# A change to a kernel

A Trainium2 kernel in Tile for eight cores. Each change is traced through the code before it is run; then its result is given, and at the end why.

## The inputs

From the reference program:

~~~python
kernel_name = 'mk_metaformer_d1_conv_nhwc128_9d13c5'
~~~

The reference program's inputs, by name, type and shape, before any split over the cores:

~~~text
x: bfloat16 [4, 256, 128, 128]
L0_conv_wq: bfloat16 [256, 256]
L0_conv_wk: bfloat16 [256, 256]
L0_conv_wv: bfloat16 [256, 256]
L0_conv_wo: bfloat16 [256, 256]
L0_conv_rq: bfloat16 [16, 16, 128, 128]
L0_conv_rk: bfloat16 [16, 16, 128, 128]
L0_conv_rv: bfloat16 [16, 16, 128, 128]
L0_conv_Gq: bfloat16 [16, 1, 1, 1]
L0_conv_Gk: bfloat16 [16, 1, 1, 1]
L0_conv_Gv1: bfloat16 [16, 1, 1, 1]
L0_conv_Gv2: bfloat16 [16, 1, 1, 1]
L0_ffn_gate_w: bfloat16 [64, 128]
L0_ffn_gate_b: bfloat16 [64]
L0_ffn_weight1: bfloat16 [64, 129, 512]
L0_ffn_weight2: bfloat16 [64, 513, 128]
~~~

## The kernel

This version passes the check below. Parts that the changes do not touch are left out, as marked.

~~~python
import concourse.bass as bass
from concourse import mybir
from concourse.masks import make_identity
dt = mybir.dt
AF = mybir.ActivationFunctionType
ALU = mybir.AluOpType
AX = mybir.AxisListType
GROUPS = [list(range(8))]
CORES = ("core_a", "core_b", "hbm")
def input_shard_spec():
    return {
        "x": (None, None, CORES, None),
        "L0_conv_rq": (None, CORES, None, None),
        "L0_conv_rk": (None, CORES, None, None),
        "L0_conv_rv": (None, CORES, None, None),
        "L0_conv_Gq": (CORES, None, None, None),
        "L0_conv_Gk": (CORES, None, None, None),
        "L0_ffn_weight1": (CORES, None, None),
        "L0_ffn_weight2": (CORES, None, None),
    }
def kernel(tc, ins, outs):
    nc = tc.nc
    f32, bf16 = dt.float32, dt.bfloat16
    x = ins["x"]
    out = outs[0]
    ACT, DVE, POOL, PE, SP = nc.scalar, nc.vector, nc.gpsimd, nc.tensor, nc.sync
    rcq = [[nc.dram_tensor(f"rcq{u}_{h}", [8, 2, 16, 1024], bf16) for h in range(2)] for u in range(8)]
    rcvv = [nc.dram_tensor(f"rcvv{u}", [8, 128, 384], bf16) for u in range(8)]
    abd = [nc.dram_tensor(f"abd{k}", [4, 8, 32, 512], bf16) for k in range(8)]
    crd = [nc.dram_tensor(f"crd{n}", [8, 128, 20], f32) for n in range(4)]
    ord_ = [nc.dram_tensor(f"ord{n}", [8, 8, 128], f32) for n in range(4)]
    def coll(stream, out_ap, in_ap, rearrange=None, repeat=None, ns=15000, sizes=None):
        with tc.collective(replica_groups=GROUPS, shared_outs=[out_ap], sems=1, stream=stream) as cc:
            (recv,) = cc.sems
            inc = cc.remote_dma_broadcast_einops(out_ap, in_ap, remote_sem=recv, rearrange=rearrange, repeat=repeat, sizes=sizes)
            cc.wait_inc(recv, inc, acquire=[out_ap], expected_ns=ns)
    from contextlib import ExitStack
    top = ExitStack()
    cst = top.enter_context(tc.sbuf_pool(name="cst", bufs=1))
    ident = cst.tile([128, 128], bf16, name="ident")
    make_identity(nc, ident[:])
    ACT.preload_act_table_set("natural_log_exp_and_others")
    main = ExitStack()
    big = main.enter_context(tc.sbuf_pool(name="big", bufs=1))
    wk = main.enter_context(tc.sbuf_pool(name="wk", bufs=1))
    ps = main.enter_context(tc.psum_pool(name="ps", bufs=1))
    def WK(tag, bufs, shape, dtype):
        return wk.tile(shape, dtype, tag=tag, bufs=bufs, name=tag)
    HOT = ("nb", "mx", "rz", "rzb", "m28", "df8", "var8", "rs8", "st8")
    def SM(shape, dtype, name):
        return wk.tile(shape, dtype, tag="sm_" + name, bufs=2 if name in HOT else 1, name=name)
    def MISC(shape, dtype, name):
        return ps.tile(shape, dtype, tag="misc", bufs=2, name=name)
    def ACC(name):
        return ps.tile([128, 512], f32, tag="acc", bufs=2, name=name)
    def XT(u, eng=None):
        n, gb = u // 2, u % 2
        xt = WK("xt", 1, [128, 2, 8, 128], bf16)
        (eng or ACT).dma_start(xt[:], x[n, :, :, :].rearrange("(k p) g j -> p k g j", p=128)[:, :, 8 * gb:8 * gb + 8, :])
        return xt
    xts = {0: XT(0, SP)}
    wT = {}
    for nm in ("wq", "wk", "wv", "wo"):
        raw = WK("xr", 1, [128, 2, 256], bf16)
        SP.dma_start(raw[:], ins["L0_conv_" + nm][:, :].rearrange("(m p) c -> p m c", p=128))
        wt = cst.tile([128, 2, 256], bf16, name=nm + "T")
        for kh in range(2):
# ... lines 68 to 77 left out
    gv1 = cst.tile([128, 16], f32, name="gv1")
    gv1b = cst.tile([128, 16], bf16, name="gv1b")
    SP.dma_start(gv1b[:], ins["L0_conv_Gv1"][:, :, :, :].rearrange("a b c d -> (a b c d)").partition_broadcast(128))
    DVE.tensor_copy(gv1[:], gv1b[:])
    vs = big.tile([128, 8, 8, 48], bf16, name="vs")
    POOL.memset(vs[:, :, :, 16:32], 0.0)
    def ln_a(st, rows, eps):
        m2 = SM([128, rows], f32, f"m2{rows}")
        df = SM([128, rows], f32, f"df{rows}")
        var = SM([128, rows], f32, f"var{rows}")
        rs = SM([128, rows], f32, f"rs{rows}")
# ... lines 89 to 97 left out
    def ln_b(p, neg):
        m2, rs = p
        if neg:
            DVE.scalar_tensor_tensor(m2[:], m2[:], -0.5, rs[:], op0=ALU.mult, op1=ALU.mult)
        else:
            DVE.tensor_scalar(m2[:], m2[:], 0.5, None, op0=ALU.mult)
    def ln_params(st, rows, eps, neg):
        p = ln_a(st, rows, eps)
        ln_b(p, neg)
        return p
    PS = {}
    def pre_stats(u, part):
        v3 = xts[u][:].rearrange("p k g j -> p (k g) j")
        if part == 0:
            PS[u] = dict(st=SM([128, 16, 6], f32, "st16"))
        st = PS[u]["st"]
        for r in range(8 * part, 8 * part + 8):
            DVE.bn_stats(st[:, r, :], v3[:, r, :])
        if part == 1:
            PS[u]["mr"] = ln_params(st, 16, 1e-6, False)
    def pre_apply(u, part):
        v3 = xts[u][:].rearrange("p k g j -> p (k g) j")
        mean, rs = PS[u]["mr"]
        for r in range(8 * part, 8 * part + 8):
            DVE.tensor_scalar(v3[:, r, :], v3[:, r, :], mean[:, r:r + 1], rs[:, r:r + 1], op0=ALU.subtract, op1=ALU.mult)
# ... lines 123 to 136 left out
    def pre_v(u, g2):
        xt = xts[u]
        pv = MISC([128, 2, 256], f32, "pv")
        for gg in range(2):
            for kh in range(2):
                PE.matmul(pv[:, gg, :], xt[:, kh, 2 * g2 + gg, :], wT["wv"][:, kh, :], start=kh == 0, stop=kh == 1)
        for gg in range(2):
            o = vs[:, :, 2 * g2 + gg, :].rearrange("w d (h c) -> w d h c", c=16)[:, :, 0:3:2, :]
            i0 = pv[:, gg, :].rearrange("w (d h c) -> w d h c", d=8, h=2)
            i1 = gv1[:].rearrange("w (d h) -> w d h", h=2).unsqueeze(3).to_broadcast([128, 8, 2, 16])
            DVE.tensor_tensor(o, i0, i1, ALU.mult)
    def pre_send(u):
        coll("v", rcvv[u][:, :, :], vs[:].rearrange("w d g c -> w d (g c)"), rearrange="R P S F -> S R P F")
    def pre_ln(u):
        for part in range(2):
            pre_stats(u, part)
        for part in range(2):
            pre_apply(u, part)
    def pre_all(u):
        pre_ln(u)
        for i in range(8):
            pre_conv(u, i)
        for i in range(4):
            pre_v(u, i)
        pre_send(u)
    pre_all(0)
    xts[1] = XT(1, SP)
    gsc_b = cst.tile([128, 2], bf16, name="gsc_b")
    gsc = cst.tile([128, 2], f32, name="gsc")
# ... lines 166 to 170 left out
    for k in range(2):
        t1 = big.tile([128, 4, 4, 8, 32], bf16, tag=f"T1_{k}", bufs=1, name=f"T1_{k}")
        t2 = big.tile([128, 2, 2, 4, 8, 32], bf16, tag=f"T2_{k}", bufs=1, name=f"T2_{k}")
# ... lines 174 to 176 left out
    Rh = [big.tile([128, 2, 32, 128], bf16, tag=f"R{h}", bufs=1, name=f"R{h}") for h in range(2)]
# ... lines 178 to 192 left out
    gv2b = cst.tile([128, 1], bf16, name="gv2b")
    gv2 = cst.tile([128, 1], f32, name="gv2")
    ACT.dma_start(gv2b[:], ins["L0_conv_Gv2"][:, 0, 0, :].unsqueeze(1).to_broadcast([16, 8, 1]))
    DVE.tensor_copy(gv2[:], gv2b[:])
    rvT = big.tile([128, 128, 48], bf16, name="rvT")
# ... lines 198 to 215 left out
    gwT = cst.tile([128, 64], bf16, name="gwT")
    gwr = cst.tile([64, 128], bf16, name="gwr")
# ... lines 218 to 221 left out
    gbb = cst.tile([128, 1], bf16, name="gbb")
    gb_ = cst.tile([128, 1], f32, name="gb_")
# ... lines 224 to 226 left out
    pm16 = cst.tile([128, 1], f32, name="pm16")
# ... lines 228 to 230 left out
    def load_v(u):
        vt = big.tile([128, 8, 8, 48], bf16, tag="vt", bufs=1, name="vt")
        SP.dma_start(vt[:].rearrange("w s g c -> w s (g c)"), rcvv[u][:, :, :].rearrange("s w f -> w s f"))
        vts[u] = vt
    def loads(k):
        u, h = k // 2, k % 2
        rq = rcq[u][h]
        T1, T2 = Tb[k % 2]
        K1 = big.tile([128, 8, 128], bf16, tag="K1", bufs=2, name="K1")
        K1r = WK("K1r", 1, [128, 4, 8, 32], bf16)
        SP.dma_start(K1r[:].rearrange("p a b c -> p (a b c)"), rq[:, 1, :, :])
        K1s[k] = (K1, K1r)
        for i in range(8):
            SP.dma_start(
                T1[16 * i:16 * i + 16, i % 4, :, :, :].rearrange("p a b c -> p (a b c)"),
                rq[i, 0, :, :])
        rt2 = rq[:, :, :, :].rearrange("i a c f -> (a c) i f")
        for rt in range(2):
            for jin in range(2):
                p0 = 64 * rt + 32 * jin
                for jp in range(2):
                    f0 = (2 * jp + jin) * 256
                    SP.dma_start(
                        T2[p0:p0 + 32, jp, jin, :, :, :].rearrange("p i g j -> p i (g j)"),
                        rt2[:, 4 * rt:4 * rt + 4, f0:f0 + 256],
                    )
    def k1copy(k):
        K1, K1r = K1s[k]
        DVE.tensor_copy(K1[:].rearrange("p g (a b) -> p a g b", a=4), K1r[:])
    nbs = {}
    def scores(k, jgb):
# ... lines 262 to 264 left out
        if jgb == 0:
            Es[k] = big.tile([128, 8, 2, 16, 32], bf16, tag="E", bufs=3, name="E")
            nbs[k] = SM([128, 1], f32, "nb")
        E, nb = Es[k], nbs[k]
        sc = ps.tile([128, 2, 512], f32, tag="sc", bufs=2, name="sc")
# ... lines 270 to 295 left out
    def zsum(k):
        E = Es[k]
        rz = SM([128, 2, 32], f32, "rz")
        rzb = SM([128, 2, 32], bf16, "rzb")
        for rt in range(2):
            pz = ACC("pz")
            for jgb in range(8):
                PE.matmul(pz[:], ident[:], E[:, jgb, rt, :, :].rearrange("w a b -> w (a b)"), start=jgb == 0, stop=jgb == 7)
            DVE.tensor_reduce(rz[:, rt, :], pz[:].rearrange("w (a i) -> w i a", a=16), axis=AX.X, op=ALU.add)
        DVE.reciprocal(rz[:], rz[:])
        DVE.tensor_copy(rzb[:], rz[:])
        rzs[k] = rzb
    def norm(k, rt):
        E = Es[k]
        DVE.tensor_tensor(E[:, :, rt, :, :], E[:, :, rt, :, :],
                          rzs[k][:, rt, :].unsqueeze(1).unsqueeze(1).to_broadcast([128, 8, 16, 32]), ALU.mult)
    def ab_tile(u, q):
        vt = vts[u]
        E2 = (Es[2 * u], Es[2 * u + 1])
        if q == 0:
            ABs[u] = WK("ab", 1, [128, 8, 512], bf16)
        AB = ABs[u]
        if q < 4:
            ic = q
            pa = ACC("pa")
            for h in range(2):
                for il in range(2):
                    i = 2 * ic + il
                    ev = E2[h][:, :, i // 4, :, :].rearrange("w jb (a b) ig -> w a jb b ig", a=4)
                    for g2 in range(2):
                        for t in range(4):
                            g8 = 4 * g2 + t
                            PE.matmul(
                                pa[32 * t:32 * t + 32, il * 256 + g2 * 128: il * 256 + (g2 + 1) * 128].rearrange("p (a b c) -> p a b c", a=4, b=8),
                                vt[:, i, g8, 16 * h:16 * h + 32],
                                ev[:, :, :, :, (i % 4) * 8 + g8],
                                start=h == 0 and il == 0 and g2 == 0, stop=h == 1, skip_group_check=True,
                                tile_position=(0, 32 * t),
                            )
            ABC(AB[:, 2 * ic:2 * ic + 2, 0:256], pa[:].rearrange("p (a b) -> p a b", a=2))
        else:
            jc = q - 4
            pb = ACC("pb")
            for h in range(2):
                for jl in range(8):
                    jg = 8 * jc + jl
                    for jq in range(4):
                        PE.matmul(
                            pb[32 * jq:32 * jq + 32, jl * 64:(jl + 1) * 64].rearrange("p (r i) -> p r i", r=2),
                            rvT[:, 32 * jq + jg, 16 * h:16 * h + 32],
                            E2[h][:, jg // 4, :, 4 * jq + jg % 4, :],
                            start=h == 0 and jl == 0, stop=h == 1, skip_group_check=True,
                            tile_position=(0, 32 * jq),
                        )
            ABC(AB[:, :, 256:512].rearrange("p i (j g) -> p i j g", g=8)[:, :, 8 * jc:8 * jc + 8, :],
                pb[:].rearrange("p (j i g) -> p i j g", j=8, i=8))
        if q == 7:
            coll("ab", abd[u][:, :, :, :], AB[:], rearrange="R (t c) S F -> S t R c F", ns=12000, sizes={"t": 4})
    abc_n = [0]
    def ABC(o, i):
        abc_n[0] += 1
        if abc_n[0] % 2:
            ACT.activation(o, i, AF.Copy)
        else:
            DVE.tensor_copy(o, i)
    trs = {}
    def tx(u, m, gh):
        tr = WK("tr", 2, [128, 8, 4, 128], bf16)
        coll("t", tr[:], P[u][m][:, 4 * gh:4 * gh + 4, :], repeat="R p g j -> S p R g j")
        trs[u, m, gh] = tr
    def put(u, m, gh):
        n, gb = u // 2, u % 2
        ov = out[n, m * 128:(m + 1) * 128, :, :].rearrange("p (r q) j -> p r q j", r=8)[:, :, 8 * gb + 4 * gh:8 * gb + 4 * gh + 4, :]
        SP.dma_start(ov, trs[u, m, gh][:])
    P = {}
    def ldx(u, m):
        n, gb = u // 2, u % 2
        xr = WK("xr", 1, [128, 8, 128], bf16)
        ACT.dma_start(xr[:], x[n, m * 128:(m + 1) * 128, 8 * gb:8 * gb + 8, :])
        P[u][("xr", m)] = xr
    def post_load(u):
        n, gb = u // 2, u % 2
        if gb == 0:
            lgs[n] = big.tile([128, 2048], f32, tag="lg", bufs=1, name="lg")
        P[u] = {}
        ldx(u, 0)
        ABr = WK("ab", 1, [128, 2, 4, 512], bf16)
        for k in range(2):
            ACT.dma_start(ABr[:, k, :, :], abd[u][:, 4 * k:4 * k + 4, :, :].rearrange("t s c f -> (s c) t f"))
        P[u]["ab"] = ABr
    def wo(u, m, gh):
        p = P[u]
        if gh == 0:
            p[m] = WK("tb", 2, [128, 8, 128], bf16)
        xr, ABr, tb = p[("xr", m)], p["ab"], p[m]
        pw = MISC([128, 4, 128], f32, "pw")
        PE.matmul(pw[:].rearrange("p a b -> p (a b)"), ident[:], xr[:, 4 * gh:4 * gh + 4, :].rearrange("p a b -> p (a b)"),
                  start=True, stop=False)
        for k in range(2):
            PE.matmul(pw[:], wT["wo"][:, k, m * 128:(m + 1) * 128], ABr[:, k, :, gh * 128:(gh + 1) * 128], start=False, stop=False)
        for k in range(2):
            PE.matmul(
                pw[:].rearrange("p g (q j) -> p g q j", q=4), wT["wo"][:, k, m * 128:(m + 1) * 128],
                ABr[:, k, :, 256:512].rearrange("p q (j g) -> p g q j", g=8)[:, 4 * gh:4 * gh + 4, :, :],
                start=False, stop=k == 1)
        ACT.activation(tb[:, 4 * gh:4 * gh + 4, :], pw[:], AF.Copy)
        if (m, gh) == (0, 1):
            ldx(u, 1)
    def pstats(u, m):
        st = SM([128, 8, 6], f32, "st8")
        for r in range(8):
            DVE.bn_stats(st[:, r, :], P[u][m][:, r, :])
        P[u][("mr", m)] = ln_a(st, 8, 1e-5)
    def papply(u, m):
        ln_b(P[u][("mr", m)], True)
        nm, rs = P[u][("mr", m)]
        ln = WK("ln", 2, [128, 8, 128], bf16)
        for r in range(8):
            ACT.activation(ln[:, r, :], P[u][m][:, r, :], AF.Identity, scale=rs[:, r:r + 1], bias=nm[:, r:r + 1])
        P[u][("ln", m)] = ln
    def gate(u, m, gq):
        ln = P[u][("ln", m)]
        lT = WK("lT", 2, [128, 512], bf16)
        pt = MISC([128, 4, 128], bf16, "pt")
        for a in range(4):
            PE.transpose(pt[:, a, :], ln[:, 4 * gq + a, :], ident[:])
        DVE.tensor_copy(lT[:], pt[:].rearrange("p a b -> p (a b)"))
        P[u][("lT", m, gq)] = lT
    def gate2(u, m, gq):
        lg = lgs[u // 2]
        lT = P[u][("lT", m, gq)]
        pl = MISC([128, 512], f32, "pl")
        PE.matmul(pl[64 * m:64 * m + 64, :], gwT[:], lT[:], start=True, stop=True, tile_position=(0, 64 * m))
        c0 = (u % 2) * 1024 + gq * 512
        ACT.activation(lg[64 * m:64 * m + 64, c0:c0 + 512], pl[64 * m:64 * m + 64, :], AF.Identity, bias=gb_[64 * m:64 * m + 64, :])
    def cand(n):
        lg = lgs[n]
        meta = SM([128, 20], f32, "meta")
        ix = SM([128, 8], dt.uint32, "ix")
        DVE.max(meta[:, 0:8], lg[:])
        DVE.max_index(ix[:], meta[:, 0:8], lg[:])
        ng = SM([128, 1], f32, "ng")
        DVE.tensor_scalar(ng[:], meta[:, 0:1], -1.0, None, op0=ALU.mult)
        se = SM([128, 2], f32, "se")
        for z in range(2):
            junk = WK("xr", 1, [128, 1024], bf16)
            ACT.activation(junk[:], lg[:, 1024 * z:1024 * z + 1024], AF.Exp, bias=ng[:], accum_out=se[:, z:z + 1])
        DVE.tensor_tensor(meta[:, 16:17], se[:, 0:1], se[:, 1:2], ALU.add)
        lo = SM([128, 8], dt.uint32, "lo")
        hi = SM([128, 8], dt.uint32, "hi")
        DVE.tensor_scalar(lo[:], ix[:], 127, None, op0=ALU.bitwise_and)
        DVE.tensor_scalar(hi[:], ix[:], 7, None, op0=ALU.logical_shift_right)
        lof = SM([128, 8], f32, "lof")
        hif = SM([128, 8], f32, "hif")
        DVE.tensor_copy(lof[:], lo[:])
        DVE.tensor_copy(hif[:], hi[:])
        tmp = SM([128, 8], f32, "tmp")
        DVE.tensor_scalar(tmp[:], pm16[:].to_broadcast([128, 8]), 1024.0, None, op0=ALU.mult)
        DVE.tensor_tensor(tmp[:], tmp[:], hif[:], ALU.add)
        DVE.scalar_tensor_tensor(meta[:, 8:16], lof[:], 128.0, tmp[:], op0=ALU.mult, op1=ALU.add)
        DVE.memset(meta[:, 17:20], 0.0)
        coll("cand", crd[n][:, :, :], meta[:], repeat="R p f -> S R p f", ns=8000)
    io = cst.tile([128, 128], f32, name="io")
    POOL.iota(io[:], [[1, 128]], base=0, channel_multiplier=0, allow_small_or_imprecise_dtypes=True)
    toks = cst.tile([128, 4, 4], f32, name="toks")
    prob = cst.tile([128, 4, 4], f32, name="prob")
    lms = {}
    def cand_load(n):
        lm = W[n]["lm"]
        for hf in range(2):
            SP.dma_start(lm[64 * hf:64 * hf + 64, :, :], crd[n][:, :, :].rearrange("r (m e) f -> e (r m) f", m=2))
    def merge(n):
        lm, Lc, Tk = W[n]["lm"], W[n]["Lc"], W[n]["Tk"]
        DVE.tensor_copy(Lc[:].rearrange("p (a k) -> p a k", k=8), lm[:, :, 0:8])
        for r in range(8):
            DVE.tensor_scalar(Tk[:, 16 * r:16 * r + 16].rearrange("p (a k) -> p a k", k=8), lm[:, 2 * r:2 * r + 2, 8:16],
                              16.0 * r, None, op0=ALU.add)
        v8 = SM([128, 8], f32, "v8")
        pos = SM([128, 8], dt.uint32, "pos")
        posf = SM([128, 8], f32, "posf")
        DVE.max(v8[:], Lc[:])
        DVE.max_index(pos[:], v8[:], Lc[:])
        DVE.tensor_copy(posf[:], pos[:])
        ngm = SM([128, 1], f32, "ngm")
        DVE.tensor_scalar(ngm[:], v8[:, 0:1], -1.0, None, op0=ALU.mult)
        ew = SM([128, 16], f32, "ew")
        ACT.activation(ew[:], lm[:, :, 0], AF.Exp, bias=ngm[:])
        p8 = SM([128, 8], f32, "p8")
        ACT.activation(p8[:], v8[:], AF.Exp, bias=ngm[:])
        tot = SM([128, 1], f32, "tot")
        DVE.scalar_tensor_tensor(ew[:], ew[:], 1.0, lm[:, :, 16], op0=ALU.mult, op1=ALU.mult, accum_out=tot[:])
        DVE.reciprocal(tot[:], tot[:])
        t8 = SM([128, 8], f32, "t8")
        for k in range(8):
            DVE.scalar_tensor_tensor(Lc[:], io[:], posf[:, k:k + 1], Tk[:], op0=ALU.is_equal, op1=ALU.mult, accum_out=t8[:, k:k + 1])
        for hf in range(2):
            q = slice(64 * hf, 64 * hf + 64)
            DVE.tensor_copy(toks[q, n, :], t8[q, hf::2])
            DVE.tensor_scalar(prob[q, n, :], p8[q, hf::2], tot[q, :], None, op0=ALU.mult)
    W = {}
    def ffn_weights():
        i1, i2 = ins["L0_ffn_weight1"], ins["L0_ffn_weight2"]
        w1 = big.tile([128, 8, 512], bf16, tag="T1_0", bufs=1, name="w1")
        w2 = big.tile([128, 8, 4, 128], bf16, tag="T2_0", bufs=1, name="w2")
        w1b = big.tile([1, 8, 640], bf16, tag="R0", bufs=1, name="w1b")
        SP.dma_start(w1[:], i1[:, 0:128, :].rearrange("e d h -> d e h"))
        for e in range(8):
            SP.dma_start(w2[:, e, :, :], i2[e, 0:512, :].rearrange("(c p) o -> p c o", p=128))
        SP.dma_start(w1b[:, :, 0:512], i1[:, 128:129, :].rearrange("e d h -> d e h"))
        SP.dma_start(w1b[:, :, 512:640], i2[:, 512:513, :].rearrange("e d o -> d e o"))
        W.update(w1=w1, w2=w2, w1b=w1b)
    ones = cst.tile([1, 1], bf16, name="ones")
    DVE.memset(ones[:], 1.0)
    onec = cst.tile([128, 1], bf16, name="onec")
    DVE.memset(onec[:], 1.0)
    pmask = cst.tile([128, 8], bf16, name="pmask")
    pid = nc.vector.partition_id()
    eall = ident[:, 0:64]
    pm2 = cst.tile([128, 64], bf16, name="pm2")
    DVE.tensor_tensor(pm2[:], ident[:, 0:64], ident[:, 64:128], ALU.add)
    DVE.tensor_copy(pmask[:], pm2[:, bass.ds(pid * 8, 8)])
    F = {}
    def fbuf(n):
        return big.tile([128, 4096], bf16, tag="T1_1" if n % 2 == 0 else "T2_1", bufs=1, name=f"fb{n}")
    def consts():
        c = big.tile([128, 8192], bf16, tag="R1", bufs=1, name="fc")
        for n in range(4):
            o = 384 + 1664 * n
            W[n] = dict(
                lm=c[:, o:o + 640].bitcast(f32).rearrange("p (a b) -> p a b", b=20),
                Lc=c[:, o + 640:o + 896].bitcast(f32), Tk=c[:, o + 896:o + 1152].bitcast(f32),
                osb=c[:, o + 1152:o + 1408].bitcast(f32), o8=c[0:8, o + 1408:o + 1664].bitcast(f32))
        idf = c[:, 0:256].bitcast(f32)
        make_identity(nc, idf)
        tri = c[:, 256:384]
        POOL.memset(tri, 1.0)
        POOL.affine_select(tri, tri, pattern=[[1, 128]], compare_op=ALU.is_gt, fill=0.0, base=0, channel_multiplier=-1)
        W.update(idf=idf, tri=tri)
    def rows_of(n):
        return out[:, :, :, :].rearrange("n o i j -> (n o i) j")
    def f1a(n):
        fb = fbuf(n)
        Tr = fb[:, 0:512].rearrange("p (c d) -> p c d", c=4)
        F[n] = dict(fb=fb, Tr=Tr)
        gii = SM([128, 4], dt.uint32, "gii")
        DVE.tensor_scalar(gii[:], toks[:, n, :], 32768.0 * n, None, op0=ALU.add)
        for c in range(4):
            POOL.indirect_dma_start(out=Tr[:, c, :], out_offset=None, in_=rows_of(n),
                                    in_offset=bass.IndirectOffsetOnAxis(ap=gii[:, c:c + 1], axis=0))
        trow = ACC("trow")
        for c in range(4):
            PE.transpose(trow[:, 128 * c:128 * c + 128], toks[:, n, c:c + 1].to_broadcast([128, 128]), W["idf"])
        eq = fb[:, 512:2560].rearrange("p (c d) -> p c d", c=4)
        for c in range(4):
            DVE.tensor_scalar(eq[:, c, :], trow[:], toks[:, n, c:c + 1], None, op0=ALU.is_equal)
        eqd = fb[:, 2560:3072].rearrange("p (c d) -> p c d", c=4)
        for c in range(4):
            DVE.tensor_tensor(eqd[:, c, :], eq[:, c, 128 * c:128 * c + 128], W["tri"], ALU.mult)
        pcnt = ACC("pcnt")
        for d in range(4):
            for c in range(d + 1):
                PE.matmul(pcnt[:, d:d + 1], eq[:, c, 128 * d:128 * d + 128] if c < d else eqd[:, d, :], onec[:],
                          start=d == 0 and c == 0, stop=c == d, skip_group_check=True)
        si = SM([128, 4], f32, "si")
        sii = SM([128, 4], dt.uint32, f"sii{n}")
        DVE.scalar_tensor_tensor(si[:], pcnt[:, 0:4], 262144.0, toks[:, n, :], op0=ALU.mult, op1=ALU.add)
        DVE.tensor_scalar(sii[:], si[:], 32768.0 * n, None, op0=ALU.add)
        F[n].update(eq=eq, sii=sii)
    def f1b(n):
        fb, Tr = F[n]["fb"], F[n]["Tr"]
        st = SM([128, 4, 6], f32, "st4")
        for c in range(4):
            DVE.bn_stats(st[:, c, :], Tr[:, c, :])
        mean, rs = ln_params(st, 4, 1e-5, False)
        lr = fb[:, 3072:3584].rearrange("p (c d) -> p c d", c=4)
        for c in range(4):
            DVE.tensor_scalar(lr[:, c, :], Tr[:, c, :], mean[:, c:c + 1], rs[:, c:c + 1], op0=ALU.subtract, op1=ALU.mult)
        Pc = SM([128, 4, 8], bf16, "Pc")
        for c in range(4):
            DVE.tensor_scalar(Pc[:, c, :], pmask[:], prob[:, n, c:c + 1], None, op0=ALU.mult)
        pp = ACC("pp")
        for c in range(4):
            PE.matmul(pp[:, 0:8], lr[:, c, :], Pc[:, c, :], start=c == 0, stop=c == 3)
        plT = SM([128, 8], bf16, "plT")
        DVE.tensor_copy(plT[:], pp[:, 0:8])
        w1, w2, w1b = W["w1"], W["w2"], W["w1b"]
        ph = ACC("ph")
        for e in range(8):
            for c in range(4):
                PE.matmul(ph[:, 4 * e + c:4 * e + c + 1], w1[:, e, 128 * c:128 * c + 128], plT[:, e:e + 1],
                          start=e == 0 and c == 0, stop=False, skip_group_check=True)
        for e in range(8):
            for c in range(4):
                PE.matmul(ph[:, 4 * e + c:4 * e + c + 1], w1b[:, e, 128 * c:128 * c + 128], ones[:], start=False, stop=True, skip_group_check=True)
        hT = SM([128, 32], bf16, "hT")
        ACT.activation(hT[:], ph[:, 0:32], AF.Gelu)
        po = ACC("po")
        for e in range(8):
            for c in range(4):
                PE.matmul(po[:, e:e + 1], w2[:, e, c, :], hT[:, 4 * e + c:4 * e + c + 1], start=e == 0 and c == 0, stop=False, skip_group_check=True)
        for e in range(8):
            PE.matmul(po[:, e:e + 1], w1b[:, e, 512:640], ones[:], start=False, stop=True, skip_group_check=True)
        oT = SM([128, 8], f32, "oT")
        DVE.tensor_copy(oT[:], po[:, 0:8])
        pot = ACC("pot")
        PE.transpose(pot[0:8, 0:128], oT[:], W["idf"])
        o8 = W[n]["o8"]
        DVE.tensor_copy(o8[:], pot[0:8, 0:128])
        coll("o", ord_[n][:, :, :], o8[:], repeat="R p f -> S R p f", ns=8000)
    def f2(n):
        fb, Tr, eq, sii = (F[n][x_] for x_ in ("fb", "Tr", "eq", "sii"))
        osb = W[n]["osb"]
        for hf in range(2):
            SP.dma_start(osb[64 * hf:64 * hf + 64, :], ord_[n][:, :, :].rearrange("r e d -> (r e) d"))
        Ws = fb[:, 2560:3072].rearrange("p (c d) -> p c d", c=4)
        for c in range(4):
            DVE.tensor_scalar(Ws[:, c, :], osb[:], prob[:, n, c:c + 1], None, op0=ALU.mult)
        pr = ACC("pr")
        for d in range(4):
            for c in range(4):
                PE.matmul(pr[:, 128 * d:128 * d + 128], eq[:, c, 128 * d:128 * d + 128], Ws[:, c, :], start=c == 0, stop=c == 3)
        orow = fb[:, 3584:4096].rearrange("p (c d) -> p c d", c=4)
        DVE.tensor_tensor(orow, pr[:].rearrange("p (c d) -> p c d", c=4), Tr, ALU.add)
        for d in range(4):
            POOL.indirect_dma_start(
                out=rows_of(n), out_offset=bass.IndirectOffsetOnAxis(ap=sii[:, d:d + 1], axis=0),
                in_=orow[:, d, :], in_offset=None, bounds_check=131071, oob_is_err=False)
    E_ = mybir.EngineType
    with tc.manual_schedule(engines={E_.PE, E_.Activation, E_.DVE, E_.SP, E_.Pool}):
        load_v(0)
# ... lines 626 to 629 left out
        def slot(u, s):
            k = 2 * u + s // 8
            w2, w3 = u + 2, u + 3
            if s in (0, 8) and k > 0:
                zsum(k - 1)
            if u == 0:
                if s in (4, 8):
                    rv_setup(s // 8)
            if s == 0 and u > 1:
                wo(u - 2, 0, 1)
            if s in (1, 2) and k > 0:
                norm(k - 1, s - 1)
            if s in (2, 3) and u > 1:
                wo(u - 2, 1, s - 2)
            if s in (1, 2, 3) and w2 < 8:
                for i in ((0, 1), (2, 3, 4), (5, 6, 7))[s - 1]:
                    pre_conv(w2, i)
            if 4 <= s <= 7 and u > 0:
                ab_tile(u - 1, 2 * s - 8)
                ab_tile(u - 1, 2 * s - 7)
            if u > 1:
                v_ = u - 2
                if s in (1, 4, 9, 12):
                    i = (1, 4, 9, 12).index(s)
                    tx(v_, i // 2, i % 2)
                if s in (4, 9, 12):
                    i = (4, 9, 12).index(s)
# ... lines 657 to 669 left out
                if s == 15:
                    put(v_, 1, 1)
                if s == 15 and u % 2 == 1:
                    cand((u - 3) // 2)
            if w2 < 8 and s in (9, 10):
                pre_v(w2, 2 * s - 18)
                pre_v(w2, 2 * s - 17)
                if s == 10:
                    pre_send(w2)
            if w3 < 8:
                if s == 11:
# ... lines 681 to 686 left out
            if s in (11, 12):
                norm(k - 1, s - 11)
            if s == 12 and u > 0:
                post_load(u - 1)
            if s == 15 and u > 0:
                wo(u - 1, 0, 0)
            if s == 7 and u > 0:
                load_v(u)
        for u in range(8):
            for s in range(16):
                k = 2 * u + s // 8
                if u == 7 and s == 8:
                    ffn_weights()
                scores(k, s % 8)
                slot(u, s)
                if s % 8 == 7 and k + 2 < 16:
                    loads(k + 2)
                    k1copy(k + 2)
        def finish_post(u, first):
            for m, gh in ((0, 0), (0, 1), (1, 0), (1, 1)):
                if (m, gh) != (0, 0) or first:
                    wo(u, m, gh)
                if gh == 1:
                    tx(u, m, 0)
                    tx(u, m, 1)
                    put(u, m, 0)
                    put(u, m, 1)
                    pstats(u, m)
                    papply(u, m)
            for m in range(2):
                for gq in range(2):
                    gate(u, m, gq)
                    gate2(u, m, gq)
        zsum(15)
        norm(15, 0)
        norm(15, 1)
        wo(6, 0, 1)
        wo(6, 1, 0)
        wo(6, 1, 1)
        for q in range(8):
            ab_tile(7, q)
            if q == 1:
                pstats(6, 0)
            if q == 3:
                papply(6, 0)
                pstats(6, 1)
            if q == 5:
                papply(6, 1)
        post_load(7)
        for m in range(2):
            for gq in range(2):
                gate(6, m, gq)
                gate2(6, m, gq)
        for i in range(4):
            tx(6, i // 2, i % 2)
            if i > 0:
                put(6, (i - 1) // 2, (i - 1) % 2)
        put(6, 1, 1)
        consts()
        for n in range(3):
            cand_load(n)
        for n in range(2):
            merge(n)
            f1a(n)
            f1b(n)
        finish_post(7, True)
        cand(3)
        f2(0)
        f2(1)
        merge(2)
        f1a(2)
        f1b(2)
        cand_load(3)
        merge(3)
        f1a(3)
        f1b(3)
        f2(2)
        f2(3)
    main.close()
    top.close()
~~~

## The check

Each version is built for the chip and then run in the instruction-level simulator with its race detector on. The run must end, and the outputs must be finite and agree with the reference within bounds. A version can fail by a data race, a semaphore race, a deadlock, NaN or inf, wrong values, a read of memory that it has not written, or a refusal by the build. The simulator fills memory that was never written with NaN and refuses most reads of bytes that still belong to an earlier tile. Tile gives a tile its slot at its first write; tiles of one tag take their slots in the order in which the code first writes them, while other ready work may be reordered; a deadlock over slots is found when the kernel is built.

## Change 1, to the kernel above

~~~diff
--- before.py
+++ after.py
@@ -28,7 +28,7 @@
     rcvv = [nc.dram_tensor(f"rcvv{u}", [8, 128, 384], bf16) for u in range(8)]
     abd = [nc.dram_tensor(f"abd{k}", [4, 8, 32, 512], bf16) for k in range(8)]
     crd = [nc.dram_tensor(f"crd{n}", [8, 128, 20], f32) for n in range(4)]
-    ord_ = [nc.dram_tensor(f"ord{n}", [8, 8, 128], f32) for n in range(4)]
+    ord_ = {J: nc.dram_tensor(f"ord{J}", [8, 8 * J, 128], f32) for J in (1, 3)}
     def coll(stream, out_ap, in_ap, rearrange=None, repeat=None, ns=15000, sizes=None):
         with tc.collective(replica_groups=GROUPS, shared_outs=[out_ap], sems=1, stream=stream) as cc:
             (recv,) = cc.sems
@@ -368,20 +368,20 @@
         ov = out[n, m * 128:(m + 1) * 128, :, :].rearrange("p (r q) j -> p r q j", r=8)[:, :, 8 * gb + 4 * gh:8 * gb + 4 * gh + 4, :]
         SP.dma_start(ov, trs[u, m, gh][:])
     P = {}
-    def ldx(u, m):
+    def ldx(u, m, eng=ACT):
         n, gb = u // 2, u % 2
         xr = WK("xr", 1, [128, 8, 128], bf16)
-        ACT.dma_start(xr[:], x[n, m * 128:(m + 1) * 128, 8 * gb:8 * gb + 8, :])
+        eng.dma_start(xr[:], x[n, m * 128:(m + 1) * 128, 8 * gb:8 * gb + 8, :])
         P[u][("xr", m)] = xr
-    def post_load(u):
+    def post_load(u, eng=ACT):
         n, gb = u // 2, u % 2
         if gb == 0:
             lgs[n] = big.tile([128, 2048], f32, tag="lg", bufs=1, name="lg")
         P[u] = {}
-        ldx(u, 0)
+        ldx(u, 0, eng)
         ABr = WK("ab", 1, [128, 2, 4, 512], bf16)
         for k in range(2):
-            ACT.dma_start(ABr[:, k, :, :], abd[u][:, 4 * k:4 * k + 4, :, :].rearrange("t s c f -> (s c) t f"))
+            eng.dma_start(ABr[:, k, :, :], abd[u][:, 4 * k:4 * k + 4, :, :].rearrange("t s c f -> (s c) t f"))
         P[u]["ab"] = ABr
     def wo(u, m, gh):
         p = P[u]
@@ -459,40 +459,41 @@
     POOL.iota(io[:], [[1, 128]], base=0, channel_multiplier=0, allow_small_or_imprecise_dtypes=True)
     toks = cst.tile([128, 4, 4], f32, name="toks")
     prob = cst.tile([128, 4, 4], f32, name="prob")
-    lms = {}
+    W, F = {}, {}
     def cand_load(n):
         lm = W[n]["lm"]
         for hf in range(2):
             SP.dma_start(lm[64 * hf:64 * hf + 64, :, :], crd[n][:, :, :].rearrange("r (m e) f -> e (r m) f", m=2))
-    def merge(n):
+    def merge_a(n):
         lm, Lc, Tk = W[n]["lm"], W[n]["Lc"], W[n]["Tk"]
         DVE.tensor_copy(Lc[:].rearrange("p (a k) -> p a k", k=8), lm[:, :, 0:8])
+        v8, pos, posf, ngm = CA(8, f32), CA(8, dt.uint32), CA(8, f32), CA(1, f32)
+        DVE.max(v8, Lc[:])
+        DVE.max_index(pos, v8, Lc[:])
+        DVE.tensor_copy(posf, pos)
+        DVE.tensor_scalar(ngm, v8[:, 0:1], -1.0, None, op0=ALU.mult)
+        ew, p8 = CA(16, f32), CA(8, f32)
+        ACT.activation(ew, lm[:, :, 0], AF.Exp, bias=ngm)
+        ACT.activation(p8, v8, AF.Exp, bias=ngm)
         for r in range(8):
             DVE.tensor_scalar(Tk[:, 16 * r:16 * r + 16].rearrange("p (a k) -> p a k", k=8), lm[:, 2 * r:2 * r + 2, 8:16],
                               16.0 * r, None, op0=ALU.add)
-        v8 = SM([128, 8], f32, "v8")
-        pos = SM([128, 8], dt.uint32, "pos")
-        posf = SM([128, 8], f32, "posf")
-        DVE.max(v8[:], Lc[:])
-        DVE.max_index(pos[:], v8[:], Lc[:])
-        DVE.tensor_copy(posf[:], pos[:])
-        ngm = SM([128, 1], f32, "ngm")
-        DVE.tensor_scalar(ngm[:], v8[:, 0:1], -1.0, None, op0=ALU.mult)
-        ew = SM([128, 16], f32, "ew")
-        ACT.activation(ew[:], lm[:, :, 0], AF.Exp, bias=ngm[:])
-        p8 = SM([128, 8], f32, "p8")
-        ACT.activation(p8[:], v8[:], AF.Exp, bias=ngm[:])
-        tot = SM([128, 1], f32, "tot")
-        DVE.scalar_tensor_tensor(ew[:], ew[:], 1.0, lm[:, :, 16], op0=ALU.mult, op1=ALU.mult, accum_out=tot[:])
-        DVE.reciprocal(tot[:], tot[:])
-        t8 = SM([128, 8], f32, "t8")
+        F[n] = dict(posf=posf, ew=ew, p8=p8)
+    def merge_b(n):
+        lm, Lc, Tk = W[n]["lm"], W[n]["Lc"], W[n]["Tk"]
+        posf, ew, p8 = (F[n][x_] for x_ in ("posf", "ew", "p8"))
+        t8, tot = CA(8, f32), CA(1, f32)
         for k in range(8):
             DVE.scalar_tensor_tensor(Lc[:], io[:], posf[:, k:k + 1], Tk[:], op0=ALU.is_equal, op1=ALU.mult, accum_out=t8[:, k:k + 1])
+        DVE.scalar_tensor_tensor(ew, ew, 1.0, lm[:, :, 16], op0=ALU.mult, op1=ALU.mult, accum_out=tot)
+        DVE.reciprocal(tot, tot)
         for hf in range(2):
             q = slice(64 * hf, 64 * hf + 64)
             DVE.tensor_copy(toks[q, n, :], t8[q, hf::2])
             DVE.tensor_scalar(prob[q, n, :], p8[q, hf::2], tot[q, :], None, op0=ALU.mult)
-    W = {}
+        gii = CA(4, dt.uint32)
+        DVE.tensor_scalar(gii, toks[:, n, :], 32768.0 * n, None, op0=ALU.add)
+        F[n]["gii"] = gii
     def ffn_weights():
         i1, i2 = ins["L0_ffn_weight1"], ins["L0_ffn_weight2"]
         w1 = big.tile([128, 8, 512], bf16, tag="T1_0", bufs=1, name="w1")
@@ -504,45 +505,51 @@
         SP.dma_start(w1b[:, :, 0:512], i1[:, 128:129, :].rearrange("e d h -> d e h"))
         SP.dma_start(w1b[:, :, 512:640], i2[:, 512:513, :].rearrange("e d o -> d e o"))
         W.update(w1=w1, w2=w2, w1b=w1b)
-    ones = cst.tile([1, 1], bf16, name="ones")
+    ones = cst.tile([1, 4], bf16, name="ones")
     DVE.memset(ones[:], 1.0)
     onec = cst.tile([128, 1], bf16, name="onec")
     DVE.memset(onec[:], 1.0)
     pmask = cst.tile([128, 8], bf16, name="pmask")
     pid = nc.vector.partition_id()
-    eall = ident[:, 0:64]
     pm2 = cst.tile([128, 64], bf16, name="pm2")
     DVE.tensor_tensor(pm2[:], ident[:, 0:64], ident[:, 64:128], ALU.add)
     DVE.tensor_copy(pmask[:], pm2[:, bass.ds(pid * 8, 8)])
-    F = {}
     def fbuf(n):
-        return big.tile([128, 4096], bf16, tag="T1_1" if n % 2 == 0 else "T2_1", bufs=1, name=f"fb{n}")
+        if n < 2:
+            return big.tile([128, 4096], bf16, tag="T1_1" if n == 0 else "T2_1", bufs=1, name=f"fb{n}")
+        return big.tile([128, 8192], bf16, tag="E", bufs=3, name=f"fb{n}")
+    def CA(cols, dtype, parts=128):
+        e = cols if dtype == bf16 else 2 * cols
+        o = W["ca"]
+        W["ca"] = o + (e + 1) // 2 * 2
+        v = W["c"][0:parts, o:o + e]
+        return v if dtype == bf16 else v.bitcast(dtype)
     def consts():
         c = big.tile([128, 8192], bf16, tag="R1", bufs=1, name="fc")
+        W.update(c=c, ca=384)
         for n in range(4):
-            o = 384 + 1664 * n
-            W[n] = dict(
-                lm=c[:, o:o + 640].bitcast(f32).rearrange("p (a b) -> p a b", b=20),
-                Lc=c[:, o + 640:o + 896].bitcast(f32), Tk=c[:, o + 896:o + 1152].bitcast(f32),
-                osb=c[:, o + 1152:o + 1408].bitcast(f32), o8=c[0:8, o + 1408:o + 1664].bitcast(f32))
+            W[n] = dict(lm=CA(320, f32).rearrange("p (a b) -> p a b", b=20), Lc=CA(128, f32), Tk=CA(128, f32),
+                        osb=CA(128, f32))
         idf = c[:, 0:256].bitcast(f32)
         make_identity(nc, idf)
         tri = c[:, 256:384]
         POOL.memset(tri, 1.0)
         POOL.affine_select(tri, tri, pattern=[[1, 128]], compare_op=ALU.is_gt, fill=0.0, base=0, channel_multiplier=-1)
         W.update(idf=idf, tri=tri)
-    def rows_of(n):
-        return out[:, :, :, :].rearrange("n o i j -> (n o i) j")
-    def f1a(n):
+    rows = out[:, :, :, :].rearrange("n o i j -> (n o i) j")
+    def SCP(name):
+        return ps.tile([128, 2, 512], f32, tag="sc", bufs=2, name=name)
+    def fb_alloc(n):
         fb = fbuf(n)
-        Tr = fb[:, 0:512].rearrange("p (c d) -> p c d", c=4)
-        F[n] = dict(fb=fb, Tr=Tr)
-        gii = SM([128, 4], dt.uint32, "gii")
-        DVE.tensor_scalar(gii[:], toks[:, n, :], 32768.0 * n, None, op0=ALU.add)
+        F[n].update(fb=fb, Tr=fb[:, 0:512].rearrange("p (c d) -> p c d", c=4))
+    def gat(n):
         for c in range(4):
-            POOL.indirect_dma_start(out=Tr[:, c, :], out_offset=None, in_=rows_of(n),
-                                    in_offset=bass.IndirectOffsetOnAxis(ap=gii[:, c:c + 1], axis=0))
-        trow = ACC("trow")
+            POOL.indirect_dma_start(out=F[n]["Tr"][:, c, :], out_offset=None, in_=rows,
+                                    in_offset=bass.IndirectOffsetOnAxis(ap=F[n]["gii"][:, c:c + 1], axis=0))
+    def eqs(n):
+        fb = F[n]["fb"]
+        tp = SCP("trow")
+        trow = tp[:, 0, :]
         for c in range(4):
             PE.transpose(trow[:, 128 * c:128 * c + 128], toks[:, n, c:c + 1].to_broadcast([128, 128]), W["idf"])
         eq = fb[:, 512:2560].rearrange("p (c d) -> p c d", c=4)
@@ -551,75 +558,83 @@
         eqd = fb[:, 2560:3072].rearrange("p (c d) -> p c d", c=4)
         for c in range(4):
             DVE.tensor_tensor(eqd[:, c, :], eq[:, c, 128 * c:128 * c + 128], W["tri"], ALU.mult)
-        pcnt = ACC("pcnt")
+        pcnt = tp[:, 1, :]
         for d in range(4):
             for c in range(d + 1):
                 PE.matmul(pcnt[:, d:d + 1], eq[:, c, 128 * d:128 * d + 128] if c < d else eqd[:, d, :], onec[:],
                           start=d == 0 and c == 0, stop=c == d, skip_group_check=True)
-        si = SM([128, 4], f32, "si")
-        sii = SM([128, 4], dt.uint32, f"sii{n}")
-        DVE.scalar_tensor_tensor(si[:], pcnt[:, 0:4], 262144.0, toks[:, n, :], op0=ALU.mult, op1=ALU.add)
-        DVE.tensor_scalar(sii[:], si[:], 32768.0 * n, None, op0=ALU.add)
+        si, sii = CA(4, f32), CA(4, dt.uint32)
+        DVE.scalar_tensor_tensor(si, pcnt[:, 0:4], 262144.0, toks[:, n, :], op0=ALU.mult, op1=ALU.add)
+        DVE.tensor_scalar(sii, si, 32768.0 * n, None, op0=ALU.add)
         F[n].update(eq=eq, sii=sii)
-    def f1b(n):
-        fb, Tr = F[n]["fb"], F[n]["Tr"]
-        st = SM([128, 4, 6], f32, "st4")
-        for c in range(4):
-            DVE.bn_stats(st[:, c, :], Tr[:, c, :])
-        mean, rs = ln_params(st, 4, 1e-5, False)
-        lr = fb[:, 3072:3584].rearrange("p (c d) -> p c d", c=4)
-        for c in range(4):
-            DVE.tensor_scalar(lr[:, c, :], Tr[:, c, :], mean[:, c:c + 1], rs[:, c:c + 1], op0=ALU.subtract, op1=ALU.mult)
-        Pc = SM([128, 4, 8], bf16, "Pc")
-        for c in range(4):
-            DVE.tensor_scalar(Pc[:, c, :], pmask[:], prob[:, n, c:c + 1], None, op0=ALU.mult)
-        pp = ACC("pp")
-        for c in range(4):
-            PE.matmul(pp[:, 0:8], lr[:, c, :], Pc[:, c, :], start=c == 0, stop=c == 3)
-        plT = SM([128, 8], bf16, "plT")
-        DVE.tensor_copy(plT[:], pp[:, 0:8])
+    def pool_rows(ns):
+        J = len(ns)
+        st = CA(24 * J, f32).rearrange("p (a b) -> p a b", b=6)
+        for j, n in enumerate(ns):
+            for c in range(4):
+                DVE.bn_stats(st[:, 4 * j + c, :], F[n]["Tr"][:, c, :])
+        mean, rs = ln_params(st, 4 * J, 1e-5, False)
+        pp = SCP("pp")[:, 0, :]
+        for j, n in enumerate(ns):
+            lr = F[n]["fb"][:, 3072:3584].rearrange("p (c d) -> p c d", c=4)
+            Pc = CA(32, bf16).rearrange("p (c e) -> p c e", c=4)
+            for c in range(4):
+                z = 4 * j + c
+                DVE.tensor_scalar(lr[:, c, :], F[n]["Tr"][:, c, :], mean[:, z:z + 1], rs[:, z:z + 1], op0=ALU.subtract, op1=ALU.mult)
+                DVE.tensor_scalar(Pc[:, c, :], pmask[:], prob[:, n, c:c + 1], None, op0=ALU.mult)
+            for c in range(4):
+                PE.matmul(pp[:, 8 * j:8 * j + 8], lr[:, c, :], Pc[:, c, :], start=j == 0 and c == 0, stop=c == 3, skip_group_check=True)
+        plT = CA(8 * J, bf16).rearrange("p (e j) -> p e j", e=8)
+        DVE.tensor_copy(plT, pp[:, 0:8 * J].rearrange("p (j e) -> p e j", e=8))
+        F["pl", J] = plT
+    def experts(ns):
+        J = len(ns)
+        plT = F["pl", J]
         w1, w2, w1b = W["w1"], W["w2"], W["w1b"]
-        ph = ACC("ph")
+        ph = SCP("ph")[:, 0, :]
+        for z in range(32):
+            e, c = z // 4, z % 4
+            PE.matmul(ph[:, J * z:J * z + J], w1[:, e, 128 * c:128 * c + 128], plT[:, e, :], start=z == 0, stop=False, skip_group_check=True)
+        for z in range(32):
+            e, c = z // 4, z % 4
+            PE.matmul(ph[:, J * z:J * z + J], w1b[:, e, 128 * c:128 * c + 128], ones[:, 0:J], start=False, stop=True, skip_group_check=True)
+        hT = CA(32 * J, bf16)
+        ACT.activation(hT, ph[:, 0:32 * J], AF.Gelu)
+        po = SCP("po")
+        for z in range(32):
+            e, c = z // 4, z % 4
+            PE.matmul(po[:, 0, J * e:J * e + J], w2[:, e, c, :], hT[:, J * z:J * z + J], start=z == 0, stop=False, skip_group_check=True)
         for e in range(8):
-            for c in range(4):
-                PE.matmul(ph[:, 4 * e + c:4 * e + c + 1], w1[:, e, 128 * c:128 * c + 128], plT[:, e:e + 1],
-                          start=e == 0 and c == 0, stop=False, skip_group_check=True)
-        for e in range(8):
-            for c in range(4):
-                PE.matmul(ph[:, 4 * e + c:4 * e + c + 1], w1b[:, e, 128 * c:128 * c + 128], ones[:], start=False, stop=True, skip_group_check=True)
-        hT = SM([128, 32], bf16, "hT")
-        ACT.activation(hT[:], ph[:, 0:32], AF.Gelu)
-        po = ACC("po")
-        for e in range(8):
-            for c in range(4):
-                PE.matmul(po[:, e:e + 1], w2[:, e, c, :], hT[:, 4 * e + c:4 * e + c + 1], start=e == 0 and c == 0, stop=False, skip_group_check=True)
-        for e in range(8):
-            PE.matmul(po[:, e:e + 1], w1b[:, e, 512:640], ones[:], start=False, stop=True, skip_group_check=True)
-        oT = SM([128, 8], f32, "oT")
-        DVE.tensor_copy(oT[:], po[:, 0:8])
-        pot = ACC("pot")
-        PE.transpose(pot[0:8, 0:128], oT[:], W["idf"])
-        o8 = W[n]["o8"]
-        DVE.tensor_copy(o8[:], pot[0:8, 0:128])
-        coll("o", ord_[n][:, :, :], o8[:], repeat="R p f -> S R p f", ns=8000)
-    def f2(n):
-        fb, Tr, eq, sii = (F[n][x_] for x_ in ("fb", "Tr", "eq", "sii"))
+            PE.matmul(po[:, 0, J * e:J * e + J], w1b[:, e, 512:640], ones[:, 0:J], start=False, stop=True, skip_group_check=True)
+        oT = CA(8 * J, f32)
+        DVE.tensor_copy(oT.rearrange("p (j e) -> p e j", e=8), po[:, 0, 0:8 * J].rearrange("p (e j) -> p e j", e=8))
+        PE.transpose(po[0:8 * J, 1, 0:128], oT, W["idf"])
+        o8 = CA(128, f32, 8 * J)
+        DVE.tensor_copy(o8, po[0:8 * J, 1, 0:128])
+        F["o8", J] = o8
+    def send_o(J):
+        o8 = F["o8", J]
+        coll("o", ord_[J][:, :, :], o8, repeat="R p f -> S R p f", ns=8000)
+    def new_rows(n, j, J):
+        fb, Tr, eq = (F[n][x_] for x_ in ("fb", "Tr", "eq"))
         osb = W[n]["osb"]
         for hf in range(2):
-            SP.dma_start(osb[64 * hf:64 * hf + 64, :], ord_[n][:, :, :].rearrange("r e d -> (r e) d"))
+            SP.dma_start(osb[64 * hf:64 * hf + 64, :], ord_[J][:, 8 * j:8 * j + 8, :])
         Ws = fb[:, 2560:3072].rearrange("p (c d) -> p c d", c=4)
         for c in range(4):
             DVE.tensor_scalar(Ws[:, c, :], osb[:], prob[:, n, c:c + 1], None, op0=ALU.mult)
-        pr = ACC("pr")
+        pr = SCP("pr")[:, 0, :]
         for d in range(4):
             for c in range(4):
                 PE.matmul(pr[:, 128 * d:128 * d + 128], eq[:, c, 128 * d:128 * d + 128], Ws[:, c, :], start=c == 0, stop=c == 3)
         orow = fb[:, 3584:4096].rearrange("p (c d) -> p c d", c=4)
         DVE.tensor_tensor(orow, pr[:].rearrange("p (c d) -> p c d", c=4), Tr, ALU.add)
+        F[n]["orow"] = orow
+    def scat(n):
         for d in range(4):
             POOL.indirect_dma_start(
-                out=rows_of(n), out_offset=bass.IndirectOffsetOnAxis(ap=sii[:, d:d + 1], axis=0),
-                in_=orow[:, d, :], in_offset=None, bounds_check=131071, oob_is_err=False)
+                out=rows, out_offset=bass.IndirectOffsetOnAxis(ap=F[n]["sii"][:, d:d + 1], axis=0),
+                in_=F[n]["orow"][:, d, :], in_offset=None, bounds_check=131071, oob_is_err=False)
     E_ = mybir.EngineType
     with tc.manual_schedule(engines={E_.PE, E_.Activation, E_.DVE, E_.SP, E_.Pool}):
         load_v(0)
@@ -702,65 +717,102 @@
                 if s % 8 == 7 and k + 2 < 16:
                     loads(k + 2)
                     k1copy(k + 2)
-        def finish_post(u, first):
-            for m, gh in ((0, 0), (0, 1), (1, 0), (1, 1)):
-                if (m, gh) != (0, 0) or first:
-                    wo(u, m, gh)
-                if gh == 1:
-                    tx(u, m, 0)
-                    tx(u, m, 1)
-                    put(u, m, 0)
-                    put(u, m, 1)
-                    pstats(u, m)
-                    papply(u, m)
-            for m in range(2):
-                for gq in range(2):
-                    gate(u, m, gq)
-                    gate2(u, m, gq)
         zsum(15)
         norm(15, 0)
         norm(15, 1)
+        consts()
+        cand_load(0)
+        cand_load(1)
         wo(6, 0, 1)
+        tx(6, 0, 0)
         wo(6, 1, 0)
+        tx(6, 0, 1)
+        put(6, 0, 0)
         wo(6, 1, 1)
+        put(6, 0, 1)
+        pstats(6, 0)
+        merge_a(0)
+        tx(6, 1, 0)
+        cand_load(2)
+        put(6, 1, 0)
         for q in range(8):
             ab_tile(7, q)
+            if q == 0:
+                papply(6, 0)
             if q == 1:
-                pstats(6, 0)
+                merge_b(0)
+            if q == 2:
+                pstats(6, 1)
             if q == 3:
-                papply(6, 0)
-                pstats(6, 1)
+                merge_a(1)
+            if q == 4:
+                papply(6, 1)
             if q == 5:
-                papply(6, 1)
-        post_load(7)
-        for m in range(2):
-            for gq in range(2):
-                gate(6, m, gq)
-                gate2(6, m, gq)
-        for i in range(4):
-            tx(6, i // 2, i % 2)
-            if i > 0:
-                put(6, (i - 1) // 2, (i - 1) % 2)
+                merge_b(1)
+            if q == 6:
+                merge_a(2)
+        post_load(7, SP)
+        tx(6, 1, 1)
         put(6, 1, 1)
-        consts()
+        for gq in range(2):
+            gate(6, 0, gq)
+        merge_b(2)
+        for gq in range(2):
+            gate2(6, 0, gq)
+        for gq in range(2):
+            gate(6, 1, gq)
+        for gq in range(2):
+            gate2(6, 1, gq)
         for n in range(3):
-            cand_load(n)
-        for n in range(2):
-            merge(n)
-            f1a(n)
-            f1b(n)
-        finish_post(7, True)
+            fb_alloc(n)
+        for n in range(3):
+            gat(n)
+        eqs(0)
+        wo(7, 0, 0)
+        wo(7, 0, 1)
+        tx(7, 0, 0)
+        put(7, 0, 0)
+        pstats(7, 0)
+        wo(7, 1, 0)
+        tx(7, 0, 1)
+        put(7, 0, 1)
+        papply(7, 0)
+        wo(7, 1, 1)
+        tx(7, 1, 0)
+        put(7, 1, 0)
+        pstats(7, 1)
+        for gq in range(2):
+            gate(7, 0, gq)
+        papply(7, 1)
+        for gq in range(2):
+            gate2(7, 0, gq)
+        for gq in range(2):
+            gate(7, 1, gq)
+        eqs(1)
+        tx(7, 1, 1)
+        for gq in range(2):
+            gate2(7, 1, gq)
         cand(3)
-        f2(0)
-        f2(1)
-        merge(2)
-        f1a(2)
-        f1b(2)
+        pool_rows((0, 1, 2))
+        eqs(2)
         cand_load(3)
-        merge(3)
-        f1a(3)
-        f1b(3)
-        f2(2)
-        f2(3)
+        put(7, 1, 1)
+        experts((0, 1, 2))
+        send_o(3)
+        merge_a(3)
+        merge_b(3)
+        fb_alloc(3)
+        gat(3)
+        eqs(3)
+        for n in range(3):
+            new_rows(n, n, 3)
+        scat(0)
+        scat(1)
+        pool_rows((3,))
+        experts((3,))
+        send_o(1)
+        scat(2)
+        new_rows(3, 0, 1)
+        scat(3)
     main.close()
     top.close()
~~~

### Trace

1. The hunks, in order.
- `ord_` becomes two DRAM tensors: `ord1` [8,8,128] and `ord3` [8,24,128].
- `ldx`/`post_load` gain `eng`.
- `merge` splits into `merge_a` and `merge_b`; small tiles move from `SM` tags into `CA` slices of `fc` (tag R1). `W, F` are defined earlier; `lms` and `eall` go.
- `ones` becomes [1,4]. `fbuf(2)` and `fbuf(3)` use tag E. `consts` uses `CA`.
- `f1a/f1b/f2` become `fb_alloc, gat, eqs, pool_rows, experts, send_o, new_rows, scat`; PSUM moves from `acc` to `sc` (two banks per tile).
- The tail is reordered and `finish_post` is unrolled.

2. Does `CA` overrun 8192 columns? It starts at 384. Each `W[n]` takes 640+256+256+256=1408, so four reach 6016. `merge_a` takes 16+16+16+2+32+16=98 and `merge_b` 16+2+8=26; four of each reach 6512. `eqs` takes 16 each, reaching 6576. `pool_rows` with J=3 takes 144+96+24=264 (6840), with J=1 48+32+8=88 (6928). `experts` takes 96+48+256=400 (7328), then 32+16+256=304 (7632). It fits. Every offset is even, so each f32 bitcast starts on 4 bytes. `idf` and `tri` occupy 0:384, below the start.

3. Is R1 free when `consts()` runs early? It follows `zsum(15)` and `norm(15,·)`, after the last `scores` call in program order. `ab_tile` reads `vt`, `rvT` and `Es`, none in R1. The new tile waits for the release of `Rh[1]`.

4. Names before use: `W` exists before `ffn_weights`. `F[n]` is made by `merge_a`, and `fb_alloc(n)`, which updates it, follows `merge_b(2)` for n=0..2 and `merge_b(3)` for n=3. `F["pl",J]` and `F["o8",J]` are set before `experts` and `send_o` read them. `fb_alloc(0)` takes T1_1 and `fb_alloc(1)` T2_1, each 4096 columns like the old shapes.

5. Tag E has 3 slots and 16 `Es` tiles. `fb2` is the 17th and takes the slot of `Es[13]`, last read in `ab_tile(6,·)`. `fb3` takes that of `Es[14]`, last read by `ab_tile(7,7)`. Both reads come before `gat(2)` and `gat(3)`. Size is 8192 columns in either case.

6. Rotation of the two-slot tags in the tail.
- `tr`: `tx(6,1,0)` needs the slot of (6,0,0), read by `put(6,0,0)` earlier. `tx(6,1,1)` needs `put(6,0,1)`. (7,0,0) needs `put(6,1,0)`, (7,0,1) needs `put(6,1,1)`, (7,1,0) needs `put(7,0,0)`, and (7,1,1) needs `put(7,0,1)`. All are earlier.
- `tb`: `wo(7,0,0)` replaces tb(6,0), whose `tx`, `pstats` and `papply` are past. `wo(7,1,0)` replaces tb(6,1), last read by `tx(6,1,1)` and `papply(6,1)`, past too.
- `ln`: `papply(7,0)` needs `gate(6,0,·)` and `papply(7,1)` needs `gate(6,1,·)`; both printed before.
- `lT`: never more than two gates before their `gate2` pair.
- `xr` and `ab`, one slot each: `wo(6,1,1)` precedes `ab_tile(7,0)` and `post_load(7)`; `cand(3)`'s `junk` follows `wo(7,1,1)`.
No request has its release later in program order.

7. Could SP or Pool block in a circle? SP order near the end is `put(7,1,0)`, `cand_load(3)`, `put(7,1,1)`, then the `osb` loads. `cand_load(3)` waits for the `cand` exchange, which needs `gate2(7,1,·)` on PE and ACT, and those need no later SP work. `gat(3)` waits for `put(7,1,1)`, already queued. `post_load(7, SP)` waits for the `ab` exchange sent in `ab_tile(7,7)`, with only earlier puts ahead of it.

8. Are gathers ordered with output writes? `gat(0..2)` read the whole `rows` view, after puts for u=0..6; samples 0..2 end at u=5. `gat(3)` is written after `put(7,1,1)`, so sample 3 is complete. Each `scat(n)` follows `gat(n)`. Tile derives these orders from the accesses to `out`.

9. PSUM: sc 2×2 + acc 2 + misc 2 banks = 8, unchanged. In `eqs`, `trow` is bank 0 and `pcnt` bank 1 of one tile, so `pcnt`'s start cannot touch `trow`. In `pool_rows`, start is set only at j=0, c=0; columns 8j..8j+7 are disjoint. The Trainium skill's PSUM page says a first matmul clears the bits of the whole bank on the 32-partition quadrants it writes (here all 128 partitions) and later groups on disjoint columns then overwrite and accumulate. At j=1, c=0 the bits of columns 8..15 are clear, so it overwrites; c=1..3 add. `ph` (J=3) uses columns 3z..3z+2, at most 95, with the same single start; `po` bank 0 uses 3e..3e+2. The transpose goes to bank 1 once `oT` has been copied.

10. Layouts for J=3. `plT[p,e,j]` is read from `pp[8j+e]`, and `plT[:, e, :]` is three contiguous columns. The `hT` column 3z+j matches `ph`. `po[:,0,3e+j]` is copied into `oT` at 8j+e, so the transpose puts (j,e) on row 8j+e of 24. `ones[:, 0:3]` fits in [1,4]. `o8` is `c[0:24]`, all written.

11. Is the new load legal? `osb[64*hf:64*hf+64, :]` is [64,128], and `ord_[J][:, 8*j:8*j+8, :]` is [8,8,128] with rank stride 24 rows, so the axes cannot merge. A shape mismatch is already present in `ACT.dma_start(gv2b[:], ...to_broadcast([16, 8, 1]))`, [128,1] against [16,8,1], in a version that passes and uses those values. Row 8r+e of `osb` is expert 8r+e, matching `pmask` at `pid * 8`.

12. Does the exchange accept 24 partitions? The einops pattern `"R p f -> S R p f"` has no fixed size, and `ord3`'s [8,24,128] matches. The helper's limits are not printed; the Trainium skill's DMA page takes a divisor of the outer dim as engine count (12 for 24), which bars nothing.

13. Merge content: `ew` is multiplied by `lm[:, :, 16]` only in `merge_b`, and `Tk` is filled in `merge_a` before `Lc` is overwritten as scratch in `merge_b`. `max_index` reads `Lc` in `merge_a`. `gii` keeps its formula. The indirect offsets are now strided slices of `fc` with dtype uint32, one column per partition as before.

14. `ln_params(st, 12, ...)` adds four 48-byte tags while many `SM` tags vanish, so space shrinks. The body of `ln_a` is left out; `st` is now a view with the same three axes.

15. No fault was met. The riskiest new access is the batched three-sample pass through shared PSUM banks and `ord3`, closed by `start=j==0 and c==0` over disjoint columns. Residual doubt lies in the 24-row exchange and the unmergeable `osb` load. The forecast is a pass.

Verdict before the run: it passes the check (chance of passing: 78 in 100).

### Result

The version passed the check.

## Why change 1 passed

A near version deadlocked:

~~~text
concourse.bass_interp.DeadlockException: Deadlock detected!
Tile lT_11037 (needed by I-11043, InstTensorCopy from kernel.py::422) is waiting for a slot of tag 'lT' (without tag= or offset=, a tile's tag is its name) of pool 'wk' (bufs=2); all of that tag's slots are held by lT_11023, lT_11030.
Tile pl_11066 (needed by I-11067, InstMatmult from kernel.py::428) is waiting for a slot of tag 'misc' of pool 'ps' (bufs=2); all of that tag's slots are held by pt_11038, pt_11045.
If the tiles on a line above must be live at the same time, raise bufs= for their tag or give some of them another tag.
[cut]
~~~

From that version to this one:

~~~diff
--- before.py
+++ after.py
@@ -620,9 +620,5 @@
         osb = W[n]["osb"]
         for hf in range(2):
-            for r in range(8):
-                p0 = 64 * hf + 8 * r
-                SP.dma_start(osb[p0:p0 + 8, :], ord_[J][r, 8 * j:8 * j + 8, :]) if J > 1 else None
-            if J == 1:
-                SP.dma_start(osb[64 * hf:64 * hf + 64, :], ord_[J][:, :, :].rearrange("r e d -> (r e) d"))
+            SP.dma_start(osb[64 * hf:64 * hf + 64, :], ord_[J][:, 8 * j:8 * j + 8, :])
         Ws = fb[:, 2560:3072].rearrange("p (c d) -> p c d", c=4)
         for c in range(4):
@@ -759,11 +755,13 @@
         tx(6, 1, 1)
         put(6, 1, 1)
-        for m in range(2):
-            for gq in range(2):
-                gate(6, m, gq)
+        for gq in range(2):
+            gate(6, 0, gq)
         merge_b(2)
-        for m in range(2):
-            for gq in range(2):
-                gate2(6, m, gq)
+        for gq in range(2):
+            gate2(6, 0, gq)
+        for gq in range(2):
+            gate(6, 1, gq)
+        for gq in range(2):
+            gate2(6, 1, gq)
         for n in range(3):
             fb_alloc(n)
~~~

The tail could most easily have broken over the two-slot tags `lT` and `misc`. `gate` takes one tile of each: `DVE.tensor_copy(lT[:], ...)` frees `pt`, and the matmul in `gate2` frees `lT` but first needs a `misc` tile for `pl`.

The near version wrote all four `gate(6, m, gq)` before the first `gate2`. Its message shows the cycle. `lT_11037`, likely that of `gate(6, 1, 0)`, waits while `lT_11023` and `lT_11030` hold both slots. `pl_11066`, which would release one, waits for `misc`, held by `pt_11038` and `pt_11045`, likely the third and fourth gates'. Those two wait for copies that need `lT` slots.

This version writes two `gate(6, 0, gq)`, `merge_b(2)`, two `gate2(6, 0, gq)`, then the same for m=1. The `u=7` tail also has two gates before their two `gate2`. So at most two `lT` are live, and every `pt` can be copied out before `pl` is asked for.

The rule that a tile needs a free slot of its tag, taken in written order, comes from the check's text and the message. The near version also differs in the `osb` loads; the printed part of the message names no tile or line of those.

The trace in hindsight. The forecast was right. Step 6 decided it: "never more than two gates before their `gate2` pair" holds for the printed tail. It did not follow `misc`, the other half of the near version's cycle; two `pt`, two copies, then two `pl` fit.

Step 7 is false in "with only earlier puts ahead of it": `cand_load(0)`, `cand_load(1)` and `cand_load(2)` also precede `post_load(7, SP)` on SP. They wait for the exchanges of `cand(0)` to `cand(2)`, called in `slot` before the tail, and for the R1 slot of `fc`, into which they write and whose release step 3 ties to the last `scores`. Neither needs later SP work, so the conclusion stands.

The recounts of steps 2, 5, 9 and 14 agree. Steps 3 and 14 lean on left-out lines, step 12 on an unprinted helper. The pass settles, in the simulator, the 24-row exchange and the `osb` load of step 11; the chip was not run.

To carry over. When a tail is reordered so that producers run ahead of consumers, count the live tiles of every tag each stage holds, PSUM tags included, and check that a consumer's own new tile does not wait for a tile that only a blocked producer can free.
